# A change to a kernel

A Trainium2 kernel in raw Bass. Each change is traced through the code before it is run; then its result is given, and at the end why.

## The inputs

The reference program's inputs, by name, type and shape:

~~~text
L0_attn_x: float32 [8, 512, 128]
L0_attn_W_in: float32 [4, 128, 776]
L0_attn_conv_w: float32 [4, 512, 4]
L0_attn_conv_b: float32 [4, 512]
L0_attn_dt_bias: float32 [4, 8]
L0_attn_A_log: float32 [4, 8]
L0_attn_D: float32 [4, 8]
L0_attn_gate_norm_w: float32 [4, 256]
L0_attn_W_out: float32 [4, 256, 128]
L0_attn_block_norm_w: float32 [4, 128]
L0_attn_final_norm_w: float32 [128]
L0_ffn_norm_weight: float32 [128]
L0_ffn_router_w: float32 [8, 128]
L0_ffn_sw1: float32 [128, 512]
L0_ffn_sb1: float32 [512]
L0_ffn_sw2: float32 [512, 128]
L0_ffn_sb2: float32 [128]
L0_ffn_ew1: float32 [8, 128, 512]
L0_ffn_eb1: float32 [8, 512]
L0_ffn_ew2: float32 [8, 512, 128]
L0_ffn_eb2: float32 [8, 128]
L0_c: float32 [8, 128]
L0_wmod: float32 [128, 768]
~~~

## The kernel

This version passes the check below. Parts that the changes do not touch are left out, as marked.

~~~python
import concourse.bass as bass
from concourse import mybir
from contextlib import ExitStack
F32 = mybir.dt.float32
BF16 = mybir.dt.bfloat16
F32R = mybir.dt.float32r
ACT = mybir.ActivationFunctionType
ALU = mybir.AluOpType
AX = mybir.AxisListType
P = 128
NB, L, DM = 8, 512, 128
NL, DI, NH, HD, DS = 4, 256, 8, 32, 128
CH = 128
NC = L // CH
NE, HE = 8, 512
STEPS = NL * NB
EXPLN = "natural_log_exp_and_others"
C_WDT, C_BNW, C_CW, C_CB, C_DTB, C_NA, C_D, C_GW = 0, 32, 33, 49, 53, 54, 55, 57
NPAR = 60
NX = NE + 1
HT = HE // P
F_B1, F_B2, F_NW, F_FW, F_RW = 0, NX * HT, NX * HT + NX, NX * HT + NX + 1, NX * HT + NX + 2
NPAR2 = F_RW + NE
K_ID, K_MASK, K_SEL, K_SELX = 0, 128, 640, 1664
K_SELD, K_M1, K_M2, K_EPS5, K_EPS8, K_TRI = 1920, 1952, 1953, 1954, 1955, 1956
NCST = K_TRI + 64
W_COL = [DI, DI + P, 2 * DI, 2 * DI + DS, 0, P]
X0, X1, TB, TC = 0, 1, 2, 3
SILU_TURN = [1, 2, 0, 3]
TURN_BANK = [4, 6, 7, 4]
def wait(eng, sem, value):
    if isinstance(value, int) and value <= 0:
        return
    eng.wait_ge(sem, value)
def build(nc, x, w_in, w_out, par, cst, c_t, wmod, par2, w1, w2, out):
    ctx = ExitStack()
    with ctx:
        scope = [ctx]
        def sb(name, cols, dt=F32, parts=P):
            return scope[0].enter_context(nc.sbuf_tensor(name, [parts, cols], dt))
        def sem(name):
            return ctx.enter_context(nc.semaphore(name))
        bank = [ctx.enter_context(nc.psum_tensor(f"bank{i}", [P, 512], F32)) for i in range(8)]
        h = sb("h", NB * L)
        xT = sb("xT", NB * L)
        PAR = sb("PAR", NL * NPAR)
        CST = sb("CST", NCST)
        MOD = sb("MOD", 48)
        ident = CST[:, K_ID:K_ID + P]
        eps5, eps8 = CST[:, K_EPS5:K_EPS5 + 1], CST[:, K_EPS8:K_EPS8 + 1]
        mean128 = sb("mean128", P)
        mean256 = sb("mean256", P)
        idb, onesb = sb("idb", P, BF16), sb("onesb", P, BF16)
        maskb = sb("maskb", 512, BF16)
        selb, nselb = sb("selb", 1024, BF16), sb("nselb", 1024, BF16)
        selxb = sb("selxb", 256, BF16)
        ones_row = sb("ones_row", P)
        PAR2 = sb("PAR2", NPAR2)
        RAW = [sb(f"RAW{w}", NX * HE) for w in range(2)]
        scope[0] = ExitStack()
        WA = [sb(f"WA{t}", P) for t in range(6)]
        WDT = sb("WDT", 32)
        WO_raw, WO = sb("WO_raw", 2 * DM), sb("WO", 2 * DM)
        sqh, lnm, rB, hn = sb("sqh", L), sb("lnm", L), sb("rB", L), sb("hn", L)
        cv = [sb(f"cv{t}", L) for t in range(4)]
        xbc = [sb(f"xbc{t}", L) for t in range(4)]
        zs = sb("zs", 2 * 2 * L)
        zraw = [sb(f"zraw{t}", L) for t in range(2)]
        u, ax, ex, ln1 = sb("u", P), sb("ax", P), sb("ex", P), sb("ln1", P)
        dt_, dA, cum, r1, r2 = sb("dt_", P), sb("dA", P), sb("cum", P), sb("r1", P), sb("r2", P)
        p0, p1, p2 = sb("p0", P, BF16), sb("p1", P, BF16), sb("p2", P, BF16)
        ecs, wdec, spend = sb("ecs", P), sb("wdec", P), sb("spend", 32, BF16)
        P4 = sb("P4", L, BF16, parts=32)
        DTW, dec = sb("DTW", 2 * P + 32), sb("dec", 32)
        xtok = [sb(f"xtok{c}", 384) for c in range(NC)]
        dtx = [sb(f"dtx{c}", DI) for c in range(NC)]
        xw = [sb(f"xw{c}", DI) for c in range(NC - 1)]
        E = [sb(f"E{g}", 512) for g in range(2)]
        M = [sb(f"M{i}", 512) for i in range(4)]
        S = [None] + [sb(f"S{c}", DI) for c in range(1, NC)]
        stmp = sb("stmp", DI)
        E2 = [sb(f"E2_{t}", 384) for t in range(2)]
        yt = [sb(f"yt{t}", L) for t in range(2)]
        ti = [sb(f"ti{t}", 384) for t in range(2)]
        y2 = [sb(f"y2_{t}", L) for t in range(2)]
        sqy = [sb(f"sqy{t}", L) for t in range(2)]
        lnY, rY, o_sb = sb("lnY", L), sb("rY", L), sb("o_sb", L)
        xin = sb("xin", NB * L)
        bst, mv, rstd, lnv = sb("bst", 32 * 6), sb("mv", 64), sb("rstd", 32), sb("lnv", 32)
        xn = sqy + y2
        cT, cS, wm = sb("cT", NB), sb("cS", NB), sb("wm", 6 * DM)
        gsg = sb("gsg", 16)
        scope[0].close()
        scope[0] = ctx
        WH = [sb(f"WH{w}", NX * HE, F32R) for w in range(2)]
        WL = [sb(f"WL{w}", NX * HE, F32R) for w in range(2)]
        nH, nL = sb("nH", 2 * L, F32R), sb("nL", 2 * L, F32R)
        hr = [RAW[0][:, t * L:(t + 1) * L] for t in range(HT - 1)]
        hH = [sb(f"hH{t}", L, F32R) for t in range(HT)]
        hL = [sb(f"hL{t}", L, F32R) for t in range(HT)]
        sqf, lnf, rf, nT = sb("sqf", L), sb("lnf", L), sb("rf", L), sb("nT", L)
        pr, prx, rnk, pm, cmb, cr = [sb(n, 32) for n in ("pr", "prx", "rnk", "pm", "cmb", "cr")]
        cgt, ceq = sb("cgt", 256), sb("ceq", 256)
        csum = sb("csum", 4)
        C3 = sb("C3", P, BF16)
        CT = sb("CT", L, BF16, parts=32)
        es, eb, ec, acc, fo, ob = [RAW[1][:, t * L:(t + 1) * L] for t in range(6)]
        B2 = sb("B2", NX)
        nb1 = sb("nb1", NX)
        gaf = sb("gaf", NB)
        s_x = [sem(f"x{q}_in") for q in range(4)]
        s_cst, s_par, s_mod = sem("cst_in"), sem("par_in"), sem("mod_in")
        const_v, const_p = sem("const_v"), sem("const_p")
        bn_v, rstd_a, xn_v, xt_mm, xt_ev = sem("bn_v"), sem("rstd_a"), sem("xn_v"), sem("xt_mm"), sem("xt_ev")
        cs_a, mod_mm, mod_v = sem("cs_a"), sem("mod_mm"), sem("mod_v")
        wa = [sem(f"wa{t}") for t in range(6)]
        zc_a = sem("zc_a")
        tap_v = [sem(f"tap{t}_v") for t in range(4)]
        s_wo, p4_in = sem("wo_in"), sem("p4_in")
        wdt_a, hup, sqh_a, ms_mm, rb_a, hn_v = sem("wdt_a"), sem("hup"), sem("sqh_a"), sem("ms_mm"), sem("rb_a"), sem("hn_v")
        dt_mm, pj_mm, silu_a, dtc_v, dta_a, tr_mm = sem("dt_mm"), sem("pj_mm"), sem("silu_a"), sem("dtc_v"), sem("dta_a"), sem("tr_mm")
        g_mm, t_mm, t_ev, d_mm, e_a, m_v, y_mm = sem("g_mm"), sem("t_mm"), sem("t_ev"), sem("d_mm"), sem("e_a"), sem("m_v"), sem("y_mm")
        px_p, st_mm, s_v, e2_mm, e2_a, yi_mm = sem("px_p"), sem("st_mm"), sem("s_v"), sem("e2_mm"), sem("e2_a"), sem("yi_mm")
        fin_v, fin_p, wos_a = sem("fin_v"), sem("fin_p"), sem("wos_a")
        sq_a, ss_mm, ry_a, out_mm, o_v = sem("sq_a"), sem("ss_mm"), sem("ry_a"), sem("out_mm"), sem("o_v")
        s_ffw, s_out = sem("ffw_in"), sem("out_done")
        wh_a, wl_v, wl_p, c3_v = sem("wh_a"), sem("wl_v"), sem("wl_p"), sem("c3_v")
        pa, pv, pm_mm = sem("prep_a"), sem("prep_v"), sem("prep_mm")
        u_mm, r_a, hi_v, lo_v, dn_mm = sem("u_mm"), sem("r_a"), sem("hi_v"), sem("lo_v"), sem("dn_mm")
        bc_mm, b2_v = sem("bc_mm"), sem("b2_v")
        cb_mm, eo_a, ec_v, acc_p, fo_v, ft_mm, ob_a = [sem(n) for n in ("cb_mm", "eo_a", "ec_v", "acc_p", "fo_v", "ft_mm", "ob_a")]
        def steps(eng, body):
            body(0, A=True, B=False, C=False, N=True)
            body(1, A=True, B=True, C=False, N=True)
            body(2, A=True, B=True, C=True, N=True)
            with eng.Fori(3, STEPS - 1) as k:
                body(k, A=True, B=True, C=True, N=True)
            body(STEPS - 1, A=True, B=True, C=True, N=False)
            body(STEPS, A=False, B=True, C=True, N=False)
            body(STEPS + 1, A=False, B=False, C=True, N=False)
        def blocks(eng, body):
            body(0, prep=True)
            body(1, prep=True)
            with eng.Fori(2, NB - 1) as b:
                body(b, prep=True)
            body(NB - 1, prep=False)
        block = ctx.enter_context(nc.Block())
        @block.sync
        def _(sp):
            def rows(src, at, n):
                return src[bass.ds(at, P * n)].rearrange("(p n) -> p n", n=n)
            def load_input(q):
                sp.dma_start(xin[:, q * 1024:(q + 1) * 1024].rearrange("p (n d) -> p n d", d=DM),
                             x[q * 1024:(q + 1) * 1024, :].rearrange("(n p) d -> p n d", p=P)).then_inc(s_x[q], 16)
            load_input(0)
            sp.dma_start(CST[:, :], cst).then_inc(s_cst, 16)
            sp.dma_start(cT[:, :], c_t).then_inc(s_mod, 16)
            sp.dma_start(wm[:, :], wmod).then_inc(s_mod, 16)
            for q in range(1, 4):
                load_input(q)
            sp.dma_start(PAR[:, :], par).then_inc(s_par, 16)
            for t in range(6):
                sp.dma_start(WA[t][:, :], rows(w_in, t * P * P, P)).then_inc(wa[t], 16)
            sp.dma_start(PAR2[:, :], par2).then_inc(s_ffw, 16)
            for w, src in enumerate((w1, w2)):
                sp.dma_start(RAW[w][:, :], src).then_inc(s_ffw, 16)
            def body(k, A, B, C, N):
                if B:
                    j = k - 1
                    at_j = sp.snap(j // NB * (2 * DM * P))
                    wait(sp, wos_a, 2 * j)
                    sp.dma_start(WO_raw[:, :], rows(w_out, at_j, 2 * DM)).then_inc(s_wo, 16)
                if N:
                    at = [sp.snap((k + 1) // NB * (6 * P * P) + t * P * P) for t in range(6)]
                for t in range(6):
                    if N:
                        wait(sp, pj_mm, 6 * k + t + 1)
                        sp.dma_start(WA[t][:, :], rows(w_in, at[t], P)).then_inc(wa[t], 16)
                if A:
                    if B:
                        wait(sp, d_mm, 8 * k)
                    wait(sp, dtc_v, 11 * k + 9)
                    for c in range(NC):
                        sp.dma_start(P4[:, c * CH:(c + 1) * CH], p2[32 * c:32 * c + 32, :]).then_inc(p4_in, 16)
            steps(sp, body)
            sp.wait_ge(s_ffw, 48)
            def store(b):
                first_row = sp.snap(b * L)
                sp.wait_ge(ob_a, b + 1)
                sp.dma_start(out[bass.ds(first_row, L), :].rearrange("(s p) d -> p s d", p=P),
                             ob.rearrange("p (s d) -> p s d", s=4)).then_inc(s_out, 16)
            store(0)
            with sp.Fori(1, NB) as b:
                store(b)
            sp.wait_ge(s_out, 16 * NB)
        @block.tensor
        def _(pe):
            mm = nc.tensor.matmul
            pe.wait_ge(cs_a, 1)
            pe.wait_ge(s_mod, 32)
            for i in range(6):
                ins = mm(bank[4][:, 8 * i:8 * i + 8], wm[:, i * DM:(i + 1) * DM], cS[:, :], start=True, stop=True)
            ins.then_inc(mod_mm, 1)
            pe.wait_ge(s_cst, 16)
            def turn_input(b, odd):
                for half, free in enumerate((hup, xt_ev)):
                    wait(pe, xn_v, 3 * b + 2 + half)
                    wait(pe, free, b - 1)
                    for n in range(4):
                        ins = nc.tensor.transpose(bank[2 * odd + half][:, n * P:(n + 1) * P],
                                                  xn[2 * odd + half][:, n * P:(n + 1) * P], ident)
                    ins.then_inc(xt_mm, 1)
# ... lines 213 to 217 left out
            def body(k, A, B, C, N):
                j, i2 = k - 1, k - 2
                if A:
# ... lines 221 to 223 left out
                    for c in range(NC):
                        ins = mm(bank[4][32 * c:32 * c + 32, 0:CH], WDT[:, :], hn[:, c * CH:(c + 1) * CH],
                                 start=True, stop=True, tile_position=(0, 32 * c))
                    ins.then_inc(dt_mm, 1)
                def project(t):
                    wait(pe, wa[t], 16 * (k + 1))
                    wait(pe, tap_v[t - 2], 4 * (k + 1))
                    mm(bank[t % 2][:, :], WA[t][:, :], hn[:, :], start=True, stop=True).then_inc(pj_mm, 1)
                def square_mean():
                    wait(pe, sq_a, 2 * (i2 + 1))
                    if B:
                        wait(pe, t_ev, 4 * j + 2)
                    else:
                        wait(pe, fin_v, 4 * (i2 + 1))
                    mm(bank[6][:, :], mean256[:, :], sqy[0][:, :], start=True, stop=False)
                    mm(bank[6][:, :], mean256[:, :], sqy[1][:, :], start=False, stop=True).then_inc(ss_mm, 1)
                def project_out():
                    wait(pe, wos_a, 2 * (i2 + 1))
                    if B:
                        wait(pe, t_ev, 4 * j + 3)
                    mm(bank[7][:, :], WO[:, 0:DM], y2[0][:, :], start=True, stop=False)
                    mm(bank[7][:, :], WO[:, DM:2 * DM], y2[1][:, :], start=False, stop=True).then_inc(out_mm, 1)
                def turn(c):
                    if c == 0:
# ... lines 248 to 257 left out
                    for n, t in enumerate((X0, X1, TB)):
                        ins = nc.tensor.transpose(bank[TURN_BANK[c]][:, n * P:(n + 1) * P],
                                                  xbc[t][:, c * CH:(c + 1) * CH], ident)
                    ins.then_inc(t_mm, 1)
                def decays(c):
                    for g in range(2):
                        i = 2 * c + g
                        if i >= 2:
                            wait(pe, e_a, 8 * j + i - 1)
                        else:
                            if i == 0:
                                wait(pe, p4_in, 64 * (j + 1))
                            wait(pe, fin_v, 4 * j - 1 + g)
                        dst = bank[2 + g]
                        pc = P4[:, c * CH:(c + 1) * CH]
                        mm(dst[:, :], idb[:, :], maskb[:, :], start=True, stop=False)
                        mm(dst[:, :], pc, nselb[0:32, g * 512:(g + 1) * 512], start=False, stop=False)
                        for n in range(4):
                            hh = 4 * g + n
                            ins = mm(dst[:, n * P:(n + 1) * P], selb[0:32, hh * P:(hh + 1) * P], pc,
                                     start=False, stop=(n == 3))
                        ins.then_inc(d_mm, 1)
                def within(c):
                    wait(pe, m_v, 8 * j + 2 * c + 2)
                    wait(pe, px_p, 7 * j + 2 * c + 1)
                    if c == 0 and C:
                        wait(pe, ry_a, 2 * i2 + 1)
                        wait(pe, o_v, i2 + 1)
                    elif c == 0:
                        wait(pe, t_ev, 4 * j + 3)
                    for hh in range(NH):
                        q = 32 * (hh % 4)
                        ins = mm(bank[6 + hh // 4][q:q + 32, c * CH:(c + 1) * CH], dtx[c][:, hh * HD:(hh + 1) * HD],
                                 M[2 * (c % 2) + hh // 4][:, (hh % 4) * CH:(hh % 4 + 1) * CH], start=True, stop=True,
                                 tile_position=(0, q))
                    ins.then_inc(y_mm, 1)
                if B:
# ... lines 295 to 297 left out
                    for c in range(NC):
                        cs = slice(c * CH, (c + 1) * CH)
                        ins = mm(bank[5][:, cs], xbc[TB][:, cs], xbc[TC][:, cs], start=True, stop=True)
                    ins.then_inc(g_mm, 1)
                    for c in range(3):
                        turn(c)
# ... lines 304 to 309 left out
                def rows_of_heads(t):
                    if t == 0:
                        wait(pe, t_ev, 4 * j + 4)
                    else:
                        wait(pe, e2_a, 2 * j + 1)
                    mm(bank[4][:, 128:512], selxb[0:32, t * P:(t + 1) * P], P4[:, 128:512],
                       start=True, stop=True).then_inc(e2_mm, 1)
# ... lines 317 to 331 left out
                if N:
                    wait(pe, sqh_a, k + 2)
                    wait(pe, zc_a, 2 * k + 1)
                    mm(bank[0][:, :], mean128[:, :], sqh[:, :], start=True, stop=True).then_inc(ms_mm, 1)
                if B:
                    within(1)
                if A:
                    project(5)
                    wait(pe, dtc_v, 11 * k + 11)
                    if N:
                        wait(pe, rb_a, 2 * k + 3)
                    else:
                        wait(pe, zc_a, 2 * k + 1)
                    nc.tensor.transpose(bank[0][:, 0:P], dt_[:, :], ident)
                    nc.tensor.transpose(bank[0][:, P:2 * P], wdec[:, :], ident)
                    mm(bank[0][:, 2 * P:2 * P + 32], onesb[:, :], spend[:, :], start=True, stop=True).then_inc(tr_mm, 1)
                if B:
                    within(2)
                    wait(pe, px_p, 7 * j + 4)
                    wait(pe, e2_a, 2 * j + 2)
                    mm(bank[4][:, 0:DI], xtok[0][:, 256:384], xw[0][:, :], start=True, stop=True)
                    mm(bank[4][:, DI:2 * DI], xtok[1][:, 256:384], xw[1][:, :], start=True, stop=True).then_inc(st_mm, 1)
                    wait(pe, m_v, 8 * j + 8)
                    wait(pe, px_p, 7 * j + 6)
                    mm(bank[5][:, 0:DI], xtok[2][:, 256:384], xw[2][:, :], start=True, stop=True).then_inc(st_mm, 1)
                if B:
                    within(3)
                if N:
                    wait(pe, dta_a, 6 * k + 5)
                    project_early(k + 1, 0)
                if B:
                    wait(pe, s_v, 5 * j + 5)
                    for t in range(2):
                        wait(pe, e_a, 8 * j + 7 + t)
                        for c in range(1, NC):
                            cs = slice(c * CH, (c + 1) * CH)
                            ins = mm(bank[2 + t][:, cs], S[c][:, t * P:(t + 1) * P], xbc[TC][:, cs], start=True, stop=True)
                        ins.then_inc(yi_mm, 1)
                if N:
                    wait(pe, zc_a, 2 * k + 2)
                    project_early(k + 1, 1)
            def project_early(n, t):
                wait(pe, wa[t], 16 * (n + 1))
                wait(pe, hn_v, n + 1)
                mm(bank[t][:, :], WA[t][:, :], hn[:, :], start=True, stop=True).then_inc(pj_mm, 1)
            pe.wait_ge(const_v, 2)
            pe.wait_ge(hup, NB)
            pe.wait_ge(sqh_a, 1)
            mm(bank[0][:, :], mean128[:, :], sqh[:, :], start=True, stop=True).then_inc(ms_mm, 1)
            pe.wait_ge(const_v, 9)
            pe.wait_ge(rb_a, 1)
            pe.wait_ge(xt_ev, NB)
            project_early(0, 0)
            project_early(0, 1)
            steps(pe, body)
            def square_mean(n):
                wait(pe, pa, 11 * n + 1)
                wait(pe, pv, 25 * n)
                mm(bank[7][:, :], mean128[:, :], sqf[:, :], start=True, stop=True).then_inc(pm_mm, 1)
            def mean(n):
                wait(pe, pv, 25 * n + 2)
                wait(pe, pa, 11 * n + 2)
                wait(pe, ob_a, n - 1)
                mm(bank[7][:, :], mean128[:, :], xT[:, bass.ds(n * L, L)], start=True, stop=True).then_inc(pm_mm, 1)
            def variance(n):
                wait(pe, pa, 11 * n + 4)
                mm(bank[7][:, :], mean128[:, :], sqf[:, :], start=True, stop=True).then_inc(pm_mm, 1)
            def square_mean_2(n):
                wait(pe, pa, 11 * n + 7)
                mm(bank[7][:, :], mean128[:, :], sqf[:, :], start=True, stop=True).then_inc(pm_mm, 1)
            def logits(n):
                wait(pe, pv, 25 * n + 6)
                for c in range(4):
                    ins = mm(bank[7][:, 8 * c:8 * c + 8], nT[:, c * P:(c + 1) * P], PAR2[:, F_RW:F_RW + NE],
                             start=True, stop=True)
                ins.then_inc(pm_mm, 1)
            def turn_weights(n):
                wait(pe, pv, 25 * n + 24)
                for c in range(4):
                    ins = nc.tensor.transpose(bank[7][:, :].bitcast(BF16)[0:32, c * P:(c + 1) * P],
                                              C3[:, 32 * c:32 * c + 32], idb[:, :])
                ins.then_inc(pm_mm, 1)
            NEXT = {9: square_mean, 15: mean, 19: variance, 25: square_mean_2, 31: logits}
            OWN = {5: turn_weights}
            def body_ff(b, prep):
                first = isinstance(b, int) and b == 0
                for e in range(NX):
# ... lines 419 to 421 left out
                    for t in range(HT):
# ... lines 423 to 435 left out
                        mm(bank[t][:, :], WL[0][:, w], nh, start=False, stop=False)
                        mm(bank[t][:, :], WH[0][:, w], nl, start=False, stop=True).then_inc(u_mm, 1)
                        if down:
                            down_product(q - 1, ep, t, first)
# ... lines 440 to 455 left out
            def down_product(q, e, t, first):
# ... lines 457 to 468 left out
                wait(pe, lo_v, HT * q + t + 1)
                mm(dst[:, :], WH[1][:, w], hL[t][:, :], start=False, stop=(t == HT - 1)).then_inc(dn_mm, 1)
            def turn_out(b):
                wait(pe, fo_v, b + 1)
                for c in range(4):
                    ins = nc.tensor.transpose(bank[7][:, c * P:(c + 1) * P], fo[:, c * P:(c + 1) * P], ident)
                ins.then_inc(ft_mm, 1)
# ... lines 476 to 493 left out
        def _(act):
            f = nc.scalar.activation
            act.wait_ge(s_mod, 32)
            f(cS[:, :], cT[:, :], ACT.Silu).then_inc(cs_a, 1)
            nc.scalar.preload_act_table_set(EXPLN)
            act.wait_ge(s_par, 16)
# ... lines 500 to 516 left out
            def norm_square(n):
                wait(act, dt_mm, n)
                f(WDT[:, :], PAR[:, bass.ds(n // NB * NPAR + C_WDT, 32)], ACT.Copy).then_inc(wdt_a, 1)
                wait(act, hup, n + 1)
                wait(act, ms_mm, n)
                f(sqh[:, :], h[:, bass.ds(n % NB * L, L)], ACT.Square).then_inc(sqh_a, 1)
            def norm_log(n):
                wait(act, ms_mm, n + 1)
                f(lnm[:, :], bank[0][:, :], ACT.Ln, bias=eps5).then_inc(rb_a, 1)
            def norm_root(n):
                wait(act, rb_a, 2 * n + 1)
                wait(act, hn_v, n)
                f(rB[:, :], lnm[:, :], ACT.Exp, scale=-0.5).then_inc(rb_a, 1)
            def body(k, A, B, C, N):
                j, i2 = k - 1, k - 2
                def decay_exp(i):
                    wait(act, d_mm, 8 * j + i + 1)
                    wait(act, m_v, 8 * j + i - 1)
                    f(E[i % 2][:, :], bank[2 + i % 2][:, :], ACT.Exp).then_inc(e_a, 1)
                def row_exp(t):
                    wait(act, e2_mm, 2 * j + 1 + t)
                    if t == 0:
                        wait(act, fin_v, 4 * j)
                    f(E2[t][:, :], bank[4][:, 128:512], ACT.Exp).then_inc(e2_a, 1)
                def tap(t):
                    wait(act, pj_mm, 6 * k + t + 1)
                    wait(act, silu_a, 6 * (k - 1) + SILU_TURN[t] + 1)
                    f(cv[t][:, :], bank[t % 2][:, :], ACT.Identity, scale=PAR[:, bass.ds(pk + C_CW + 4 * t + 3, 1)],
                      bias=PAR[:, bass.ds(pk + C_CB + t, 1)]).then_inc(tap_v[t], 1)
                def turned(c):
                    wait(act, t_mm, 4 * j + c + 1)
                    if c == 0:
                        wait(act, px_p, 7 * j)
                        wait(act, st_mm, 2 * j)
                    f(xtok[c][:, :], bank[TURN_BANK[c]][:, 0:384], ACT.Copy).then_inc(t_ev, 1)
# ... lines 552 to 587 left out
                if A:
                    wait(act, dtc_v, 11 * k + 4)
                    f(ecs[:, :], cum[:, :], ACT.Exp, scale=-1.0, bias=cum[:, CH - 1:CH]).then_inc(dta_a, 1)
                if N:
                    norm_square(k + 1)
# ... lines 593 to 598 left out
                if A:
                    wait(act, silu_a, 6 * k)
                    wait(act, pj_mm, 6 * k + 5)
                    f(zraw[0][:, :], bank[0][:, :], ACT.Copy).then_inc(zc_a, 1)
                if B:
                    row_exp(1)
# ... lines 605 to 617 left out
                if A:
                    wait(act, pj_mm, 6 * k + 6)
                    f(zraw[1][:, :], bank[1][:, :], ACT.Copy).then_inc(zc_a, 1)
                    wait(act, tr_mm, k + 1)
                    wait(act, px_p, 7 * k)
                    wait(act, dta_a, 6 * k)
                    f(DTW[:, :], bank[0][:, 0:288], ACT.Copy).then_inc(dta_a, 1)
                if A:
# ... lines 626 to 637 left out
                    for t in range(2):
                        if t == 0:
                            wait(act, zc_a, 2 * k + 2)
                        wait(act, fin_p, 4 * (k - 1))
                        f(zs[:, bass.ds((k % 2) * 2 * L + t * L, L)], zraw[t][:, :], ACT.Silu).then_inc(silu_a, 1)
            norm_square(0)
            norm_log(0)
# ... lines 645 to 649 left out
            def split(e):
                for w in range(2):
                    cs = slice(e * HE, (e + 1) * HE)
                    f(WH[w][:, cs], RAW[w][:, cs], ACT.Copy).then_inc(wh_a, 1)
            def root(n, count, eps):
                f(lnf[:, :], bank[7][:, :], ACT.Ln, bias=eps).then_inc(pa, 1)
                wait(act, pa, 11 * n + count)
                f(rf[:, :], lnf[:, :], ACT.Exp, scale=-0.5).then_inc(pa, 1)
            def square_h(n):
                f(sqf[:, :], h[:, bass.ds(n * L, L)], ACT.Square).then_inc(pa, 1)
            def root_h(n):
                wait(act, pm_mm, 6 * n + 1)
                root(n, 2, eps5)
            def square_x(n):
                wait(act, pv, 25 * n + 3)
                f(sqf[:, :], nT[:, :], ACT.Square).then_inc(pa, 1)
            def root_x(n):
                wait(act, pm_mm, 6 * n + 3)
                root(n, 5, eps5)
            def square_m(n):
                wait(act, pv, 25 * n + 5)
                f(sqf[:, :], nT[:, :], ACT.Square).then_inc(pa, 1)
            def root_m(n):
                wait(act, pm_mm, 6 * n + 4)
                root(n, 8, eps8)
            def halve(n):
                wait(act, pv, 25 * n + 6)
                f(nH[:, bass.ds((n % 2) * L, L)], nT[:, :], ACT.Copy).then_inc(pa, 1)
            def exp_logits(n):
                wait(act, pm_mm, 6 * n + 5)
                f(pr[:, :], bank[7][:, 0:32], ACT.Exp, scale=-1.0).then_inc(pa, 1)
            NEXT = {2: square_h, 9: root_h, 17: square_x, 20: root_x, 23: square_m, 26: root_m, 29: halve, 32: exp_logits}
            def finish(q, e):
                wait(act, dn_mm, HT * (q + 1))
                f(es if e == 0 else eb, bank[4 + e % 2][:, :], ACT.Identity, bias=B2[:, e:e + 1]).then_inc(eo_a, 1)
# ... lines 685 to 711 left out
            def copy_out(b):
                wait(act, ft_mm, b + 1)
                wait(act, s_out, 16 * b)
                f(ob, bank[7][:, :], ACT.Copy).then_inc(ob_a, 1)
# ... lines 716 to 720 left out
            act.wait_ge(wl_v, HT - 1)
            blocks(act, body_ff)
            wait(act, ec_v, NE * NB - 1)
            finish(NB * NX - 1, NX - 1)
            copy_out(NB - 1)
        @block.vector
        def _(dve):
            tt, ts, stt = nc.vector.tensor_tensor, nc.vector.tensor_scalar, nc.vector.scalar_tensor_tensor
            cp = nc.vector.tensor_copy
            nc.vector.memset(mean128[:, :], 1.0 / DM).then_inc(const_v, 1)
            nc.vector.memset(mean256[:, :], 1.0 / DI).then_inc(const_v, 1)
            nc.vector.memset(ones_row[:, :], 1.0).then_inc(const_v, 1)
            nc.vector.memset(onesb[:, :], 1.0).then_inc(const_v, 1)
            dve.wait_ge(s_cst, 16)
            cp(idb[:, :], ident).then_inc(const_v, 1)
            cp(maskb[:, :], CST[:, K_MASK:K_MASK + 512]).then_inc(const_v, 1)
            cp(selb[:, :], CST[:, K_SEL:K_SEL + 1024]).then_inc(const_v, 1)
            ts(nselb[:, :], CST[:, K_SEL:K_SEL + 1024], -1.0, None, ALU.mult).then_inc(const_v, 1)
            cp(selxb[:, :], CST[:, K_SELX:K_SELX + 256]).then_inc(const_v, 1)
            for n in range(32):
                if n % 8 == 0:
                    dve.wait_ge(s_x[n // 8], 16)
                nc.vector.bn_stats(bst[:, 6 * n:6 * n + 6], xin[:, n * P:(n + 1) * P]).then_inc(bn_v, 1)
            dve.wait_ge(bn_v, 32)
            for n in range(32):
                nc.vector.bn_aggr(mv[:, 2 * n:2 * n + 2], bst[:, 6 * n:6 * n + 6]).then_inc(bn_v, 1)
            dve.wait_ge(mod_mm, 1)
            dve.wait_ge(rstd_a, 1)
            cp(MOD[:, :], bank[4][:, 0:48]).then_inc(mod_v, 1)
            ts(PAR[:, :].rearrange("p (l n) -> p l n", n=NPAR)[:, :, C_NA],
               PAR[:, :].rearrange("p (l n) -> p l n", n=NPAR)[:, :, C_NA], -1.0, None, ALU.mult).then_inc(const_p, 1)
# ... lines 752 to 760 left out
            dve.wait_ge(mod_v, 5)
            stt(out=m3[:, :, 2, :], in0=m3[:, :, 2, :], scalar=0.25, in1=g2, op0=ALU.max, op1=ALU.mult).then_inc(mod_v, 1)
            dve.wait_ge(rstd_a, 3)
            mvv = mv[:, :].rearrange("p (n two) -> p n two", two=2)
            def normalise(b, odd):
                xb = xin[:, bass.ds(b * L, L)]
                xnv = xn[2 * odd][:, :].rearrange("p (n d) -> p n d", d=DM)
                mean = mv[:, bass.ds(b * 8, 8)].rearrange("p (n two) -> p n two", two=2)[:, :, 0:1].to_broadcast([P, 4, DM])
                rs = rstd[:, bass.ds(b * 4, 4)].unsqueeze(2).to_broadcast([P, 4, DM])
                wait(dve, xt_mm, 2 * b - 2)
                tt(xnv, xb.rearrange("p (n d) -> p n d", d=DM), mean, ALU.subtract).then_inc(xn_v, 1)
                wait(dve, xn_v, 3 * b + 1)
                tt(xnv, xnv, rs, ALU.mult).then_inc(xn_v, 1)
                cp(xn[2 * odd + 1][:, :], xb).then_inc(xn_v, 1)
            normalise(0, 0)
            normalise(1, 1)
# ... lines 777 to 779 left out
            def body(k, A, B, C, N):
                j, i2 = k - 1, k - 2
                if A:
                    pk = dve.snap(k // NB * NPAR)
                def step_size():
                    wait(dve, dt_mm, k + 1)
                    ts(u[:, :], bank[4][:, 0:CH], PAR[:, bass.ds(pk + C_DTB, 1)], None, ALU.add).then_inc(dtc_v, 1)
                def tap(t, s):
                    cw = pk + C_CW + 4 * t
                    src = bank[t % 2]
                    if s == 0:
                        wait(dve, pj_mm, 6 * k + t + 1)
                        wait(dve, silu_a, 6 * (k - 1) + SILU_TURN[t] + 1)
                        ts(cv[t][:, :], src[:, :], PAR[:, bass.ds(cw + 3, 1)], PAR[:, bass.ds(pk + C_CB + t, 1)],
                           ALU.mult, ALU.add).then_inc(tap_v[t], 1)
                    else:
                        wait(dve, tap_v[t], 4 * k + s)
                        stt(out=cv[t][:, s:L], in0=src[:, 0:L - s], scalar=PAR[:, bass.ds(cw + 3 - s, 1)],
                            in1=cv[t][:, s:L], op0=ALU.mult, op1=ALU.add).then_inc(tap_v[t], 1)
                def apply_decay(i):
                    c = i // 2
                    wait(dve, e_a, 8 * j + i + 1)
                    if i == 0:
                        wait(dve, g_mm, j + 1)
                    wait(dve, y_mm, 4 * j + c - 1)
                    tt(M[i % 4][:, :].rearrange("p (n t) -> p n t", n=4),
                       E[i % 2][:, :].rearrange("p (n t) -> p n t", n=4),
                       bank[5][:, c * CH:(c + 1) * CH].unsqueeze(1).to_broadcast([P, 4, CH]),
                       ALU.mult).then_inc(m_v, 1)
                def softplus():
                    wait(dve, dta_a, 6 * k + 3)
                    wait(dve, tr_mm, k)
                    stt(out=dt_[:, :], in0=u[:, :], scalar=0.0, in1=ln1[:, :], op0=ALU.max, op1=ALU.add).then_inc(dtc_v, 1)
                def step_decay():
                    wait(dve, dtc_v, 11 * k + 2)
                    ts(dA[:, :], dt_[:, :], PAR[:, bass.ds(pk + C_NA, 1)], None, ALU.mult).then_inc(dtc_v, 1)
                def running_sum():
                    wait(dve, dtc_v, 11 * k + 3)
                    nc.vector.tensor_tensor_scan(cum[:, :], ones_row[:, :], dA[:, :], 0.0, ALU.mult, ALU.add).then_inc(dtc_v, 1)
                def part_0():
                    wait(dve, dtc_v, 11 * k + 4)
                    cp(p0[:, :], cum[:, :]).then_inc(dtc_v, 1)
                def rest_1():
                    wait(dve, dtc_v, 11 * k + 5)
                    stt(out=r1[:, :], in0=p0[:, :], scalar=CST[:, K_M1:K_M1 + 1], in1=cum[:, :],
                        op0=ALU.mult, op1=ALU.add).then_inc(dtc_v, 1)
                def part_1():
                    wait(dve, dtc_v, 11 * k + 6)
                    cp(p1[:, :], r1[:, :]).then_inc(dtc_v, 1)
                def rest_2():
                    wait(dve, dtc_v, 11 * k + 7)
                    stt(out=r2[:, :], in0=p1[:, :], scalar=CST[:, K_M2:K_M2 + 1], in1=r1[:, :],
                        op0=ALU.mult, op1=ALU.add).then_inc(dtc_v, 1)
                def part_2():
                    wait(dve, dtc_v, 11 * k + 8)
                    wait(dve, p4_in, 64 * k)
                    cp(p2[:, :], r2[:, :]).then_inc(dtc_v, 1)
                def decay_to_end():
                    wait(dve, dta_a, 6 * k + 4)
                    tt(wdec[:, :], dt_[:, :], ecs[:, :], ALU.mult).then_inc(dtc_v, 1)
                def chunk_decay():
                    wait(dve, dtc_v, 11 * k + 9)
                    ts(spend[:, :], CST[:, K_SELD:K_SELD + 32], p2[:, CH - 1:CH], None, ALU.mult).then_inc(dtc_v, 1)
                def scale_out():
                    wait(dve, out_mm, i2 + 1)
                    wait(dve, ry_a, 2 * i2 + 2)
                    wait(dve, hup, NB + i2)
                    tt(o_sb[:, :], bank[7][:, :], rY[:, :], ALU.mult).then_inc(o_v, 1)
                if B:
                    pj = dve.snap(j // NB * NPAR)
                if A:
                    tap(0, 0)
                    tap(1, 0)
                    tap(0, 1)
                    step_size()
                    tap(1, 1)
                    tap(0, 2)
                    tap(1, 2)
                    tap(0, 3)
                if B:
                    apply_decay(0)
                if A:
                    softplus()
                if B:
                    apply_decay(1)
                if A:
                    step_decay()
                    tap(1, 3)
                    running_sum()
                    part_0()
                if B:
                    apply_decay(2)
                if A:
                    tap(2, 1)
                    rest_1()
                if B:
                    apply_decay(3)
                if A:
                    tap(2, 2)
                    part_1()
                if C:
                    scale_out()
                if A:
                    tap(2, 3)
                    rest_2()
                    tap(3, 1)
                    part_2()
                    tap(3, 2)
                    decay_to_end()
                    chunk_decay()
                if B:
                    apply_decay(4)
                if A:
                    tap(3, 3)
                if B:
                    for i in range(5, 8):
# ... lines 896 to 898 left out
                if B:
                    wait(dve, st_mm, 2 * j + 1)
                    wait(dve, yi_mm, 2 * j)
                    cp(S[1][:, :], bank[4][:, 0:DI]).then_inc(s_v, 1)
                    for c in range(2, NC):
                        wait(dve, s_v, 5 * j + 2 * c - 3)
                        tt(stmp[:, :].rearrange("p (h d) -> p h d", h=NH), S[c - 1][:, :].rearrange("p (h d) -> p h d", h=NH),
                           dec[:, (c - 1) * NH:c * NH].unsqueeze(2).to_broadcast([P, NH, HD]), ALU.mult).then_inc(s_v, 1)
                        wait(dve, s_v, 5 * j + 2 * c - 2)
                        if c == 3:
# ... lines 909 to 921 left out
            def norm_apply(n):
                wait(dve, rb_a, 2 * n + 2)
                wait(dve, pj_mm, 6 * n)
                stt(out=hn[:, :], in0=h[:, bass.ds(n % NB * L, L)], scalar=PAR[:, bass.ds(n // NB * NPAR + C_BNW, 1)],
                    in1=rB[:, :], op0=ALU.mult, op1=ALU.mult).then_inc(hn_v, 1)
# ... lines 927 to 929 left out
            dve.wait_ge(hup, NB + STEPS)
            tt(gaf[:, :], MOD[:, 16:24], PAR2[:, F_FW:F_FW + 1].to_broadcast([P, NB]), ALU.mult).then_inc(c3_v, 1)
            nc.vector.memset(C3[:, :], 0.0).then_inc(c3_v, 1)
            b1_last = PAR2[:, F_B1:F_B1 + NX * HT].rearrange("p (e t) -> p e t", t=HT)[:, :, HT - 1]
# ... lines 934 to 937 left out
            def v(ins, n=0, own=None):
                ins.then_inc(pv, 1)
                if own:
                    wait(dve, pv, 25 * n + own)
            def four(t):
                return t[:, :].rearrange("p (s e) -> p s e", s=4)
            def pairs(t):
                return t[:, :].rearrange("p (s e f) -> p s e f", s=4, e=NE)
            def add_mamba(n):
                xb = xT[:, bass.ds(n * L, L)]
                wait(dve, pa, 11 * n + 3)
                wait(dve, pv, 25 * n - 18)
                v(stt(out=nT[:, :], in0=h[:, bass.ds(n * L, L)], scalar=gaf[:, bass.ds(n, 1)], in1=rf[:, :],
                      op0=ALU.mult, op1=ALU.mult), n, 1)
                v(tt(xb, nT[:, :], xb, ALU.add), n, 2)
            def centre(n):
                wait(dve, pm_mm, 6 * n + 2)
                v(tt(nT[:, :], xT[:, bass.ds(n * L, L)], bank[7][:, :], ALU.subtract))
            def modulate(n):
                wait(dve, pa, 11 * n + 6)
                v(tt(nT[:, :], nT[:, :], rf[:, :], ALU.mult), n, 4)
                v(ts(nT[:, :], nT[:, :], MOD[:, bass.ds(n + 32, 1)], MOD[:, bass.ds(n + 24, 1)], ALU.mult, ALU.add))
            def scale(n):
                wait(dve, pa, 11 * n + 9)
                v(stt(out=nT[:, :], in0=nT[:, :], scalar=PAR2[:, F_NW:F_NW + 1], in1=rf[:, :], op0=ALU.mult, op1=ALU.mult))
            def halve(n):
                par = bass.ds((n % 2) * L, L)
                wait(dve, pa, 11 * n + 10)
                v(tt(nL[:, par], nT[:, :], nH[:, par].bitcast(F32), ALU.subtract))
            def sigmoid(n):
                wait(dve, pa, 11 * n + 11)
                v(ts(prx[:, :], pr[:, :], 1.0, None, ALU.add), n, 8)
                v(nc.vector.reciprocal(pm[:, :], prx[:, :]), n, 9)
            def rank(n):
                inner, outer = four(pm).unsqueeze(2).to_broadcast([P, 4, NE, NE]), four(pm).unsqueeze(3).to_broadcast([P, 4, NE, NE])
                tri = CST[:, K_TRI:K_TRI + 64].rearrange("p (e f) -> p e f", e=NE).unsqueeze(1).to_broadcast([P, 4, NE, NE])
                v(tt(pairs(cgt), inner, outer, ALU.is_gt))
                v(tt(pairs(ceq), inner, outer, ALU.is_equal), n, 11)
                v(tt(pairs(ceq), pairs(ceq), tri, ALU.mult), n, 12)
            def rank_2(n):
                v(tt(cgt[:, :], cgt[:, :], ceq[:, :], ALU.add), n, 13)
                v(nc.vector.tensor_reduce(rnk[:, :], cgt[:, :].rearrange("p (q f) -> p q f", f=NE), AX.X, ALU.add), n, 14)
            def routing(n):
                v(stt(out=pm[:, :], in0=rnk[:, :], scalar=1.5, in1=pm[:, :], op0=ALU.is_lt, op1=ALU.mult), n, 15)
                v(nc.vector.tensor_reduce(csum[:, :], four(pm), AX.X, ALU.add), n, 16)
                v(ts(csum[:, :], csum[:, :], 1e-6, None, ALU.add), n, 17)
                v(nc.vector.reciprocal(csum[:, :], csum[:, :]), n, 18)
                v(tt(four(cmb), four(pm), csum[:, :].unsqueeze(2).to_broadcast([P, 4, NE]), ALU.mult), n, 19)
            def parts(n):
                c3 = C3[:, :].rearrange("p (s q e) -> p s q e", s=4, q=4)
                wait(dve, pm_mm, 6 * n)
                v(cp(c3[:, :, 0, :], four(cmb)), n, 20)
                v(tt(four(cr), four(cmb), c3[:, :, 0, :], ALU.subtract), n, 21)
                v(cp(c3[:, :, 1, :], four(cr)), n, 22)
                v(tt(four(cr), four(cr), c3[:, :, 1, :], ALU.subtract), n, 23)
                v(cp(c3[:, :, 2, :], four(cr)))
            def weights_in(n):
                wait(dve, pm_mm, 6 * n + 6)
                wait(dve, cb_mm, NE * n)
                v(cp(CT[:, :], bank[7][:, :].bitcast(BF16)[0:32, 0:L]))
            NEXT = {10: add_mamba, 16: centre, 21: modulate, 28: scale, 30: halve, 33: sigmoid, 34: rank}
            OWN = {0: rank_2, 1: routing, 2: parts, 6: weights_in}
            def weigh(q, b, e):
                count = NE * b + e
                wait(dve, cb_mm, count)
                wait(dve, eo_a, q + 1)
                wait(dve, acc_p, count - 1)
                tt(ec, bank[6][:, :], eb, ALU.mult).then_inc(ec_v, 1)
            def finish(b):
                wait(dve, acc_p, NE * (b + 1))
                wait(dve, ft_mm, b)
                stt(out=fo, in0=acc, scalar=MOD[:, bass.ds(b + 40, 1)], in1=xT[:, bass.ds(b * L, L)],
                    op0=ALU.mult, op1=ALU.add).then_inc(fo_v, 1)
# ... lines 1011 to 1040 left out
            def split(e):
                cs = slice(e * HE, (e + 1) * HE)
                wait(dve, wh_a, 2 * e + 1)
                tt(WL[0][:, cs], RAW[0][:, cs], WH[0][:, cs].bitcast(F32), ALU.subtract).then_inc(wl_v, 1)
# ... lines 1045 to 1055 left out
        def _(pool):
            tt = nc.gpsimd.tensor_tensor
            def body(k, A, B, C, N):
                j, i2 = k - 1, k - 2
                if B:
                    wait(pool, dta_a, 6 * j + 5)
                    for c in range(NC):
# ... lines 1063 to 1065 left out
                        tt(dtx[c][:, :].rearrange("p (h d) -> p h d", h=NH), xv,
                           DTW[:, 32 * c:32 * c + NH].unsqueeze(2).to_broadcast([P, NH, HD]), ALU.mult).then_inc(px_p, 1)
                        if c < NC - 1:
                            if c == 0:
                                wait(pool, st_mm, 2 * j)
                            tt(xw[c][:, :].rearrange("p (h d) -> p h d", h=NH), xv,
                               DTW[:, P + 32 * c:P + 32 * c + NH].unsqueeze(2).to_broadcast([P, NH, HD]),
                               ALU.mult).then_inc(px_p, 1)
                if C:
# ... lines 1075 to 1077 left out
                if B:
                    for t in range(2):
# ... lines 1080 to 1083 left out
                        wait(pool, out_mm, j)
                        tt(y2[t][:, :], yt[t][:, :], zs[:, bass.ds((j % 2) * 2 * L + t * L, L)], ALU.mult).then_inc(fin_p, 1)
            steps(pool, body)
            for e in range(NX):
# ... lines 1088 to 1091 left out
            def add_expert(e, b):
                wait(pool, ec_v, NE * b + e)
                if e == 1:
                    wait(pool, eo_a, NX * b + 1)
                    wait(pool, fo_v, b)
                    tt(acc, es, ec, ALU.add).then_inc(acc_p, 1)
                else:
                    wait(pool, acc_p, NE * b + e - 1)
                    tt(acc, acc, ec, ALU.add).then_inc(acc_p, 1)
            for e in range(1, NX):
                add_expert(e, 0)
            with pool.Fori(1, NB) as b:
                for e in range(1, NX):
                    add_expert(e, b)
def constants():
    import numpy as np
    c = np.zeros((P, NCST), np.float32)
    p, t = np.arange(P)[:, None], np.arange(P)[None, :]
    c[:, K_ID:K_ID + P] = p == t
    c[:, K_MASK:K_MASK + 512] = np.tile(np.where(t >= p, 0.0, -1e30), (1, 4))
    row, head = p % 32, p % 8
    used = row < 24
    c[:, K_SEL:K_SEL + 1024] = used & (head == np.arange(1024)[None, :] // P)
    c[:, K_SELX:K_SELX + 256] = used & (head == np.arange(256)[None, :] // HD)
    q = np.arange(32)[None, :]
    c[:, K_SELD:K_SELD + 32] = used & (head == q % 8) & (p // 32 == q // 8)
    c[:, K_M1] = -(row[:, 0] >= 8).astype(np.float32)
    c[:, K_M2] = -(row[:, 0] >= 16).astype(np.float32)
    c[:, K_EPS5], c[:, K_EPS8] = 1e-5, 1e-8
    e = np.arange(64)[None, :]
    c[:, K_TRI:K_TRI + 64] = (e % 8) < (e // 8)
    return c
def parameters(v):
    import numpy as np
    out = np.zeros((P, NL, NPAR), np.float32)
    w_dt = v["L0_attn_W_in"][:, :, 768:776]
    for part in range(3):
# ... lines 1129 to 1136 left out
    out[:, :, C_CB:C_CB + 4] = v["L0_attn_conv_b"].reshape(NL, 4, P).transpose(2, 0, 1)
    out[:, :, C_D:C_D + 2] = np.repeat(v["L0_attn_D"], HD, axis=1).reshape(NL, 2, P).transpose(2, 0, 1)
    out[:, :, C_GW:C_GW + 2] = v["L0_attn_gate_norm_w"].reshape(NL, 2, P).transpose(2, 0, 1)
    return out.reshape(P, NL * NPAR)
def feed_forward(v):
    import numpy as np
    out = np.zeros((P, NPAR2), np.float32)
    b1 = np.concatenate([v["L0_ffn_sb1"][None], v["L0_ffn_eb1"]])
    out[:, F_B1:F_B1 + NX * HT] = b1.reshape(NX * HT, P).T
    out[:, F_B2:F_B2 + NX] = np.concatenate([v["L0_ffn_sb2"][None], v["L0_ffn_eb2"]]).T
    out[:, F_NW] = v["L0_ffn_norm_weight"]
    out[:, F_FW] = v["L0_attn_final_norm_w"]
    out[:, F_RW:F_RW + NE] = v["L0_ffn_router_w"].T
    w1 = np.concatenate([v["L0_ffn_sw1"][None], v["L0_ffn_ew1"]]).transpose(1, 0, 2).reshape(P, NX * HE)
    w2 = np.concatenate([v["L0_ffn_sw2"][None], v["L0_ffn_ew2"]]).reshape(NX, HT, P, DM)
    w2 = w2.transpose(2, 0, 1, 3).reshape(P, NX * HE)
    return out, np.ascontiguousarray(w1), np.ascontiguousarray(w2)
def projection(v):
    import numpy as np
    return np.stack([v["L0_attn_W_in"][:, :, c:c + P] for c in W_COL], axis=1).reshape(-1)
def kernel(**inputs):
    import numpy as np
    import concourse.bacc as bacc
    from concourse.bass_utils import run_bass_kernel_spmd
    v = {n: np.asarray(a) for n, a in inputs.items()}
    par2, w1, w2 = feed_forward(v)
    arrays = {
        "x_in": v["L0_attn_x"].reshape(NB * L, DM),
        "w_in": projection(v),
        "w_out": v["L0_attn_W_out"].reshape(NL, 2, P, DM).transpose(0, 2, 1, 3).reshape(-1),
# ... lines 1167 to 1176 left out
    args = [nc.dram_tensor(n, a.shape, mybir.dt.from_np(a.dtype), kind="ExternalInput").ap() for n, a in arrays.items()]
    out = nc.dram_tensor("out", (NB * L, DM), F32, kind="ExternalOutput").ap()
# ... lines 1179 to 1182 left out
~~~

## The check

Each version is built for the chip and then run in the instruction-level simulator with its race detector on. The run must end, and the outputs must be finite and agree with the reference within bounds. A version can fail by a data race, a semaphore race, a deadlock, NaN or inf, wrong values, a read of memory that it has not written, or a refusal by the build. The simulator fills memory that was never written with NaN and refuses most reads of bytes that still belong to an earlier tile.

## Change 1, to the kernel above

~~~diff
--- before.py
+++ after.py
@@ -51,7 +51,6 @@
         mean128 = sb("mean128", P)
         mean256 = sb("mean256", P)
         idb, onesb = sb("idb", P, BF16), sb("onesb", P, BF16)
-        maskb = sb("maskb", 512, BF16)
         selb, nselb = sb("selb", 1024, BF16), sb("nselb", 1024, BF16)
         selxb = sb("selxb", 256, BF16)
         ones_row = sb("ones_row", P)
@@ -76,6 +75,7 @@
         dtx = [sb(f"dtx{c}", DI) for c in range(NC)]
         xw = [sb(f"xw{c}", DI) for c in range(NC - 1)]
         E = [sb(f"E{g}", 512) for g in range(2)]
+        GM = sb("GM", 512)
         M = [sb(f"M{i}", 512) for i in range(4)]
         S = [None] + [sb(f"S{c}", DI) for c in range(1, NC)]
         stmp = sb("stmp", DI)
@@ -88,7 +88,7 @@
         xin = sb("xin", NB * L)
         bst, mv, rstd, lnv = sb("bst", 32 * 6), sb("mv", 64), sb("rstd", 32), sb("lnv", 32)
         xn = sqy + y2
-        cT, cS, wm = sb("cT", NB), sb("cS", NB), sb("wm", 6 * DM)
+        cT, cS, wm = sb("cT", NB), sb("cS", NB), zs[:, 0:6 * DM]
         gsg = sb("gsg", 16)
         scope[0].close()
         scope[0] = ctx
@@ -114,7 +114,7 @@
         bn_v, rstd_a, xn_v, xt_mm, xt_ev = sem("bn_v"), sem("rstd_a"), sem("xn_v"), sem("xt_mm"), sem("xt_ev")
         cs_a, mod_mm, mod_v = sem("cs_a"), sem("mod_mm"), sem("mod_v")
         wa = [sem(f"wa{t}") for t in range(6)]
-        zc_a = sem("zc_a")
+        zc_a, gm_v = sem("zc_a"), sem("gm_v")
         tap_v = [sem(f"tap{t}_v") for t in range(4)]
         s_wo, p4_in = sem("wo_in"), sem("p4_in")
         wdt_a, hup, sqh_a, ms_mm, rb_a, hn_v = sem("wdt_a"), sem("hup"), sem("sqh_a"), sem("ms_mm"), sem("rb_a"), sem("hn_v")
@@ -155,7 +155,7 @@
             load_input(0)
             sp.dma_start(CST[:, :], cst).then_inc(s_cst, 16)
             sp.dma_start(cT[:, :], c_t).then_inc(s_mod, 16)
-            sp.dma_start(wm[:, :], wmod).then_inc(s_mod, 16)
+            sp.dma_start(wm, wmod).then_inc(s_mod, 16)
             for q in range(1, 4):
                 load_input(q)
             sp.dma_start(PAR[:, :], par).then_inc(s_par, 16)
@@ -270,8 +270,7 @@
                             wait(pe, fin_v, 4 * j - 1 + g)
                         dst = bank[2 + g]
                         pc = P4[:, c * CH:(c + 1) * CH]
-                        mm(dst[:, :], idb[:, :], maskb[:, :], start=True, stop=False)
-                        mm(dst[:, :], pc, nselb[0:32, g * 512:(g + 1) * 512], start=False, stop=False)
+                        mm(dst[:, :], pc, nselb[0:32, g * 512:(g + 1) * 512], start=True, stop=False)
                         for n in range(4):
                             hh = 4 * g + n
                             ins = mm(dst[:, n * P:(n + 1) * P], selb[0:32, hh * P:(hh + 1) * P], pc,
@@ -351,7 +350,7 @@
                     wait(pe, e2_a, 2 * j + 2)
                     mm(bank[4][:, 0:DI], xtok[0][:, 256:384], xw[0][:, :], start=True, stop=True)
                     mm(bank[4][:, DI:2 * DI], xtok[1][:, 256:384], xw[1][:, :], start=True, stop=True).then_inc(st_mm, 1)
-                    wait(pe, m_v, 8 * j + 8)
+                    wait(pe, gm_v, j + 1)
                     wait(pe, px_p, 7 * j + 6)
                     mm(bank[5][:, 0:DI], xtok[2][:, 256:384], xw[2][:, :], start=True, stop=True).then_inc(st_mm, 1)
                 if B:
@@ -378,7 +377,7 @@
             pe.wait_ge(hup, NB)
             pe.wait_ge(sqh_a, 1)
             mm(bank[0][:, :], mean128[:, :], sqh[:, :], start=True, stop=True).then_inc(ms_mm, 1)
-            pe.wait_ge(const_v, 9)
+            pe.wait_ge(const_v, 8)
             pe.wait_ge(rb_a, 1)
             pe.wait_ge(xt_ev, NB)
             project_early(0, 0)
@@ -733,7 +732,6 @@
             nc.vector.memset(onesb[:, :], 1.0).then_inc(const_v, 1)
             dve.wait_ge(s_cst, 16)
             cp(idb[:, :], ident).then_inc(const_v, 1)
-            cp(maskb[:, :], CST[:, K_MASK:K_MASK + 512]).then_inc(const_v, 1)
             cp(selb[:, :], CST[:, K_SEL:K_SEL + 1024]).then_inc(const_v, 1)
             ts(nselb[:, :], CST[:, K_SEL:K_SEL + 1024], -1.0, None, ALU.mult).then_inc(const_v, 1)
             cp(selxb[:, :], CST[:, K_SELX:K_SELX + 256]).then_inc(const_v, 1)
@@ -796,16 +794,20 @@
                         wait(dve, tap_v[t], 4 * k + s)
                         stt(out=cv[t][:, s:L], in0=src[:, 0:L - s], scalar=PAR[:, bass.ds(cw + 3 - s, 1)],
                             in1=cv[t][:, s:L], op0=ALU.mult, op1=ALU.add).then_inc(tap_v[t], 1)
+                def mask_products():
+                    wait(dve, g_mm, j + 1)
+                    wait(dve, m_v, 8 * j)
+                    tt(GM[:, :], bank[5][:, :], CST[:, K_MASK:K_MASK + 512], ALU.mult).then_inc(gm_v, 1)
                 def apply_decay(i):
                     c = i // 2
                     wait(dve, e_a, 8 * j + i + 1)
                     if i == 0:
-                        wait(dve, g_mm, j + 1)
+                        wait(dve, gm_v, j + 1)
                     wait(dve, y_mm, 4 * j + c - 1)
-                    tt(M[i % 4][:, :].rearrange("p (n t) -> p n t", n=4),
-                       E[i % 2][:, :].rearrange("p (n t) -> p n t", n=4),
-                       bank[5][:, c * CH:(c + 1) * CH].unsqueeze(1).to_broadcast([P, 4, CH]),
-                       ALU.mult).then_inc(m_v, 1)
+                    stt(out=M[i % 4][:, :].rearrange("p (n t) -> p n t", n=4),
+                        in0=E[i % 2][:, :].rearrange("p (n t) -> p n t", n=4), scalar=1.0,
+                        in1=GM[:, c * CH:(c + 1) * CH].unsqueeze(1).to_broadcast([P, 4, CH]),
+                        op0=ALU.min, op1=ALU.mult).then_inc(m_v, 1)
                 def softplus():
                     wait(dve, dta_a, 6 * k + 3)
                     wait(dve, tr_mm, k)
@@ -855,6 +857,9 @@
                     tap(1, 1)
                     tap(0, 2)
                     tap(1, 2)
+                if B:
+                    mask_products()
+                if A:
                     tap(0, 3)
                 if B:
                     apply_decay(0)
@@ -1108,7 +1113,7 @@
     c = np.zeros((P, NCST), np.float32)
     p, t = np.arange(P)[:, None], np.arange(P)[None, :]
     c[:, K_ID:K_ID + P] = p == t
-    c[:, K_MASK:K_MASK + 512] = np.tile(np.where(t >= p, 0.0, -1e30), (1, 4))
+    c[:, K_MASK:K_MASK + 512] = np.tile(t >= p, (1, 4))
     row, head = p % 32, p % 8
     used = row < 24
     c[:, K_SEL:K_SEL + 1024] = used & (head == np.arange(1024)[None, :] // P)
~~~

### Trace

1. Hunks in order.
 - `maskb` goes (1024 B per partition, outer scope). `GM` (512 fp32, 2048 B) enters the first inner scope after `E`.
 - `wm` becomes `zs[:, 0:6 * DM]`, dropping 3072 B, and its DMA takes the view directly.
 - Semaphore `gm_v` is added.
 - `decays` loses the `idb`/`maskb` product, and the `nselb` product takes `start=True`.
 - PE's wait before the bank 5 state product changes from `m_v` 8j+8 to `gm_v` j+1.
 - `const_v` 9 becomes 8, and one copy goes.
 - `mask_products` writes `GM` from bank 5 and `CST`. `apply_decay` becomes an `stt` with min then mult, reading `GM`.
 - `mask_products` is called before `tap(0, 3)`.
 - The `K_MASK` columns become 1 and 0.

2. Space and overlay. The outer scope shrinks by 1024 B and the first inner scope by 1024 B net, so no allocation pressure appears. In the inner scope the buffers before `E` sum to 64192 B: 42112 through `zraw`, 50880 through `dec`, 57024 through `xtok`, 61120 through `dtx`, 64192 through `xw`. `E` takes 4096, so `GM` sits at 68288 to 70336. `WH` spans 0 to 36864 and `WL` 36864 to 73728, hence `GM` underlies `WL[1]`. The last `GM` read is `apply_decay(7)` of j=31. It increments `m_v`; `within(3)` waits `m_v` 8j+8 and feeds `y_mm`, which leads through the output path to the final h update. DVE itself waits `hup, NB + STEPS`. The waits before the Pool weight splits are left out, so that gate is not asserted.

3. Is `wm` intact when PE reads it? The DMA writes `zs` columns 0 to 767 and raises `s_mod`; PE waits `s_mod` 32 before the six products. The first printed write to `zs` is ACT's Silu in body(0), t=0, at columns 0 to 511, after `zc_a` 2. `zc_a` 2 follows `pj_mm` 6, which PE raises on matmuls issued after the wm products. The Trainium skill's tensor page says matmuls start and complete in program order, so the wm reads are over. Body(1) writes columns 1024 upward. The sliced view holds 768 columns, and the largest slice is `wm[:, 640:768]`. Closed by the `zc_a, 2 * k + 2` wait.

4. `const_v`: the remaining increments are mean128, mean256, ones_row, onesb, idb, selb, nselb and selxb, eight in all. `pe.wait_ge(const_v, 8)` therefore needs every one. The earlier wait for 2 still covers the two means. `idb` remains in use by `turn_weights`.

5. Accumulation in banks 2 and 3. The `nselb` product covers `dst[:, :]`, 128 partitions by 512 columns, with `start=True`. It clears the bank's bits and overwrites all 512 columns. Four `selb` products then add into columns n*128 to n*128+127. No column adds to stale data. Operands are `P4` (32 partitions) and `nselb[0:32, ...]`, both bf16, contraction 32 on each side. `p4_in` guards `P4`, as the unchanged wait shows.

6. Is `GM` ordered? Step j=0: `g_mm` 1, and `m_v` 0 is skipped; the product writes `GM` and raises `gm_v` to 1; `apply_decay(0)` waits 1. A same-engine read after write on VectorE needs a semaphore, and `gm_v` supplies it. Later i=1 to 7 come after that wait on the same queue. Step j=1 waits `m_v` 8, meaning all eight readers of step 0 ended; j=31 waits 248. DVE alone increments `gm_v`, and each value has one step. The mask bytes in `CST` arrive before `dve.wait_ge(s_cst, 16)`.

7. Bank 5. Four products, one per chunk, write all 512 columns before `g_mm` rises. `mask_products` reads 512 columns, and that is now the only printed DVE read of them. PE's state product then overwrites columns 0 to 255 after `gm_v` j+1. Does weakening that wait uncover anything else? Its SBUF operands are `xtok[2]` and `xw[2]`, covered by `px_p` 7j+6 (Pool counts c=0: 1, 2; c=1: 3, 4; c=2: 5, 6). `M`'s reads in `within(3)` do not rely on it, since `within(3)` waits `m_v` 8j+8 itself. The next step's `g_mm` product comes after PE's `s_v` 5j+5 wait, covering the state reads. No two engines meet in the bank on the printed lines.

8. Deadlock from moving the `g_mm` wait ahead of `tap(0, 3)`? PE raises `g_mm` after the `dt_mm` products and lines 295 to 297, which are left out. The printed `g_mm` products read `xbc[TB]` and `xbc[TC]` of step j, whose taps ended in DVE's previous body. `project(2)` needs `tap_v[0]` 4(k+1), hence `tap(0, 3)`; its call is left out, but the printed order puts nothing but dt products and the helper definitions before the `if B:` block. For k=1: `tap(0,1)`, `step_size`, `tap(1,1)`, `tap(0,2)` and `tap(1,2)` run, then `g_mm` 1, then `tap(0,3)`. No printed cycle arises. The last trip k=32 has A false and only B calls, so `mask_products` still precedes `apply_decay(0)`.

9. Operands of the new instructions. `mask_products` takes one PSUM input and one SBUF input, within the one-PSUM limit. The `stt` uses an immediate 1.0 and views of two free dimensions, [4,128] with step 0 on `GM`; the passing `m3[:, :, 2, :]` `stt` already uses two free dimensions that do not merge. `E` and `GM` both start at partition 0.

10. Values. The mask used to make the exponent -1e30 for t<s. Now that exponent is cum_t − cum_s with a sign reversal, so it is positive there: with `dt` near 0.7 and A near 1, up to roughly 0.7·127 = 89, near the fp32 exp limit. Can `E` hold inf? Yes, if the decays are strong. `op0=ALU.min` with 1.0 comes first, so inf becomes 1, and 1 times the masked 0 is 0. No inf·0 forms. For t≥s cum is non-increasing, so the true factor is at most 1 and the min alters only rounding. `M` equals the former product, and the mask indexing t>=p is the same triangle. An inf in `E` as an intermediate remains the open point; whether it is objected to depends on input magnitudes not printed and on how the check treats intermediates.

11. Weighing. Order, banks, counts and operands close on printed lines. The riskiest new access is the early overwrite of bank 5, closed by `wait(pe, gm_v, j + 1)`. The remaining risk is a transient inf in `E`, clamped by `op0=ALU.min` before any product. A pass is forecast, with inf as the alternative.

Verdict before the run: it passes the check (chance of passing: 66 in 100).

### Result

The version produced NaN or inf.

~~~text
NonfiniteError: dt.float32@bank2_set:[[512, 128], [1, 512]]_acted has 1815 nonfinite elements, 2.76947021484375%
~~~

## Trying a fix

Step 10 left this open. The 1815 nonfinite elements come from a 128 by 512 activation of `bank2`, the `ACT.Exp` in `decay_exp`, so `ALU.min` acts too late. The exponent needs clamping before Exp; ACT can do that itself while `E` and the bank are already held.

~~~diff
--- before.py
+++ after.py
@@ -115,5 +115,5 @@
         cs_a, mod_mm, mod_v = sem("cs_a"), sem("mod_mm"), sem("mod_v")
         wa = [sem(f"wa{t}") for t in range(6)]
-        zc_a, gm_v = sem("zc_a"), sem("gm_v")
+        zc_a, gm_v, er_a = sem("zc_a"), sem("gm_v"), sem("er_a")
         tap_v = [sem(f"tap{t}_v") for t in range(4)]
         s_wo, p4_in = sem("wo_in"), sem("p4_in")
@@ -532,5 +532,7 @@
                     wait(act, d_mm, 8 * j + i + 1)
                     wait(act, m_v, 8 * j + i - 1)
-                    f(E[i % 2][:, :], bank[2 + i % 2][:, :], ACT.Exp).then_inc(e_a, 1)
+                    f(E[i % 2][:, :], bank[2 + i % 2][:, :], ACT.Relu, scale=-1.0).then_inc(er_a, 1)
+                    wait(act, er_a, 8 * j + i + 1)
+                    f(E[i % 2][:, :], E[i % 2][:, :], ACT.Exp, scale=-1.0).then_inc(e_a, 1)
                 def row_exp(t):
                     wait(act, e2_mm, 2 * j + 1 + t)
~~~

Relu of the negated exponent is at least 0, so the second activation computes exp(min(x, 0)), at most 1. Allowed triangle entries keep their value; the others become 1 and meet the zero in `GM`. `er_a` orders the in-place read, eight counts a step, and `e_a` still rises after both operations. No buffer is added. Remaining risks are Relu's table set and a fault at left-out lines that the NaN stop hid. Chance of passing: 84 in 100.

The patched version passed the check.

The pass confirms that bounding the exponent before `ACT.Exp` removes the nonfinite result, and that Relu and the in-place Exp are ordered by `er_a`; the patched version was not run on a chip. It cures the fault and keeps `GM` and the dropped mask matmul. It adds one activation per `decay_exp`, eight a step, and leaves `ALU.min` with 1.0 redundant, since `E` is now bounded at its source.

## Why change 1 failed

The check fails a version by inf at the activation that produces it, whatever a later one would make of it. Before the change, the product of `idb` and `maskb` put −1e30 into the bank where t < s, so Exp gave 0 there. Without it cum_t − cum_s is positive there, and fp32 Exp overflows above about 88.7.

On a chip only the checker's objection would likely remain: min(inf, 1.0) is 1, and 1·0 is 0 (not run).

The trace in hindsight. Step 10 reached the place but did not settle it. It derived a positive exponent, then supplied "`dt` near 0.7 and A near 1", values printed nowhere, and got 89, already past the 88.7 limit it called "near". It then left open "how the check treats intermediates", although the check lists "NaN or inf" as a failure of its own, beside wrong values.

Two printed lines pointed to the answer: the removed `np.where(t >= p, 0.0, -1e30)` was the only bound on the exponent before `ACT.Exp`, and the added `op0=ALU.min` runs after `E` is written. Step 11 named the transient inf as the remaining risk, yet let a clamp downstream of the Exp weigh for a pass.

Step 8 also misreads the trips, without effect on the result: `body(STEPS, A=False, B=True, C=True, N=False)` is k=32 and calls `scale_out()` as well, and the last trip is k=33, with only C. `mask_products` still precedes `apply_decay(0)` at k=32.

The patched version keeps the order, counts and space of steps 2 to 9 and passes, so the clamp's place was what decided. Step 10's claim that `M` equals the former product fits the code, but it concerns the final value.

To carry over. When a mask moves from before an Exp to a multiply after it, bound the unmasked exponent against about 88.7 before the Exp; a later min or zero factor does not help if the check rejects inf on the way.
